# A change to a kernel

A Trainium2 kernel in Tile. Each change is traced through the code before it is run; then its result is given, and at the end why.

## The inputs

From the reference program:

~~~python
kernel_name = 'mk_recurrent_d1_jaxref_r2_9564ea'
_drawn_inputs = setup_inputs
def setup_inputs(seed: int=0):
    np.random.seed(seed)
    _w = jnp.asarray
    def _L0_attn_setup():
        import jax, jax.numpy as jnp
        import numpy as np
        D_MODEL = 1024
        N_HEADS = 16
        HEAD_DIM = D_MODEL // N_HEADS
        SCALE = HEAD_DIM ** (-0.5)
        key = jax.random.key(seed)
        ks = jax.random.split(key, 9)
        B, L, D = (4, 2048, D_MODEL)
        s = 1.0 / np.sqrt(D)
        inp = {'x': jax.random.normal(ks[0], (B, L, D), dtype=jnp.float32)}
        inp['Wq'] = jax.random.normal(ks[1], (D, D), dtype=jnp.float32) * s
        inp['bq'] = jnp.zeros((D,), dtype=jnp.float32)
        inp['Wk'] = jax.random.normal(ks[2], (D, D), dtype=jnp.float32) * s
        inp['bk'] = jnp.zeros((D,), dtype=jnp.float32)
        inp['Wv'] = jax.random.normal(ks[3], (D, D), dtype=jnp.float32) * s
        inp['bv'] = jnp.zeros((D,), dtype=jnp.float32)
        inp['Wo'] = jax.random.normal(ks[4], (D, D), dtype=jnp.float32) * s
        inp['bo'] = jnp.zeros((D,), dtype=jnp.float32)
        return inp
    _L0_attn_in = _L0_attn_setup()
    def _L0_ffn_setup():
        import jax, jax.numpy as jnp
        import numpy as np
        E = 8
        K = 2
        CAP = 256
        H = 1024
        F = 4096
        key = jax.random.key(seed)
        ks = jax.random.split(key, 6)
        inp = {'hidden_states': jax.random.normal(ks[0], (2, 512, H), jnp.float32), 'router_w': jax.random.normal(ks[1], (E, H), jnp.float32) * (0.01 / np.sqrt(H)), 'w1': jax.random.normal(ks[2], (F, H), jnp.float32) * (1.0 / np.sqrt(H)), 'b1': jax.random.normal(ks[3], (F,), jnp.float32) * 0.01, 'w2': jax.random.normal(ks[4], (H, F), jnp.float32) * (1.0 / np.sqrt(F)), 'b2': jax.random.normal(ks[5], (H,), jnp.float32) * 0.01}
        return inp
    _L0_ffn_in = _L0_ffn_setup()
    _d = {'L0_attn_x': _L0_attn_in['x'], 'L0_attn_Wq': _L0_attn_in['Wq'], 'L0_attn_bq': _L0_attn_in['bq'], 'L0_attn_Wk': _L0_attn_in['Wk'], 'L0_attn_bk': _L0_attn_in['bk'], 'L0_attn_Wv': _L0_attn_in['Wv'], 'L0_attn_bv': _L0_attn_in['bv'], 'L0_attn_Wo': _L0_attn_in['Wo'], 'L0_attn_bo': _L0_attn_in['bo'], 'L0_ffn_router_w': _L0_ffn_in['router_w'], 'L0_ffn_w1': _L0_ffn_in['w1'], 'L0_ffn_b1': _L0_ffn_in['b1'], 'L0_ffn_w2': _L0_ffn_in['w2'], 'L0_ffn_b2': _L0_ffn_in['b2']}
    _x0 = _d['L0_attn_x']
    _d['L0_attn_x'] = jax.random.normal(jax.random.fold_in(jax.random.key(seed), 1), (4, 1024, 1024), dtype=_x0.dtype)
    del _x0
    return _d
def setup_inputs(seed=0):
    import zlib
    import numpy as np
    out = dict(_drawn_inputs(seed))
    spreads = {'L0_attn_bq': (0.0, 0.432),
     'L0_attn_bk': (0.0, 0.333),
     'L0_attn_bv': (0.0, 0.1),
     'L0_attn_bo': (0.0, 2.0)}
    factors = {'L0_ffn_b1': 8.0, 'L0_ffn_b2': 8.0}
    for name, (base, spread) in spreads.items():
        noise = np.random.default_rng([zlib.crc32(name.encode()), seed]).standard_normal(out[name].shape)
        drawn = base * np.exp(spread * noise) if base else spread * noise
        out[name] = jnp.asarray(drawn.astype(out[name].dtype))
    for name, factor in factors.items():
        out[name] = (out[name] * factor).astype(out[name].dtype)
    return out
~~~

## The kernel

This version passes the check below. Lines that stand in the diff are not repeated here, as marked.

~~~python
from contextlib import ExitStack
import concourse.bass as bass
import concourse.tile as tile
from concourse import bass_isa, mybir
from concourse._compat import with_exitstack
from concourse.masks import make_identity, make_upper_triangular
F32 = mybir.dt.float32
F32R = mybir.dt.float32r
BF16 = mybir.dt.bfloat16
I32 = mybir.dt.int32
AF = mybir.ActivationFunctionType
ALU = mybir.AluOpType
AX = mybir.AxisListType
PSUM = bass.MemoryType.PSUM
DRAM = bass.MemoryType.DRAM
P = 128
NT = 4096
D = 1024
NF = 4096
# ... lines 20 to 32 stand in the diff
    tc: tile.TileContext,
    x: bass.AP,
    wq: bass.AP,
    wk: bass.AP,
    wv: bass.AP,
    wo: bass.AP,
    w1: bass.AP,
    w2: bass.AP,
    rw: bass.AP,
    bias: bass.AP,
    out: bass.AP,
):
    nc = tc.nc
    cp = ctx.enter_context(tc.tile_pool(name="const", bufs=1))
    big = ctx.enter_context(tc.tile_pool(name="big", bufs=1))
    wp = ctx.enter_context(tc.tile_pool(name="wp", bufs=3))
    tp = ctx.enter_context(tc.tile_pool(name="tp", bufs=2))
    dp = ctx.enter_context(tc.tile_pool(name="dp", bufs=1, space=DRAM))
    mmp = ctx.enter_context(tc.tile_pool(name="mmp", bufs=4, space=PSUM))
    trp = ctx.enter_context(tc.tile_pool(name="trp", bufs=2, space=PSUM))
    kvs = dp.tile([NT, D], F32, name="kvs")
    lst = dp.tile([NT, 2], I32, name="lst")
    ident = cp.tile([P, P], F32, name="ident")
    make_identity(nc, ident)
    tri = cp.tile([P, P], BF16, name="tri")
    make_upper_triangular(nc, tri, val=1.0, diag=True)
    ones_b = cp.tile([P, P], BF16, name="ones_b")
# ... lines 60 to 66 stand in the diff
        ssum, ident[: 2 * NE, 0:NE], ident[: 2 * NE, NE : 2 * NE], ALU.add
    )
    bs = cp.tile([P, 5 * DC + NF // P], F32, name="bs")
    nc.scalar.dma_start(bs, bias)
    bq, bk, bv, bo, b2 = (bs[:, i * DC : (i + 1) * DC] for i in range(5))
    b1 = bs[:, 5 * DC :]
    rw_raw = cp.tile([P, DC, NE], F32, name="rw_raw")
    nc.scalar.dma_start(rw_raw, rw)
    rws = cp.tile([P, DC, P], F32R, name="rws")
    nc.gpsimd.memset(rws.bitcast(F32), 0.0)
    nc.scalar.copy(rws[:, :, 0:NE], rw_raw)
    nc.vector.tensor_tensor(
        rws[:, :, NE : 2 * NE], rw_raw, rws[:, :, 0:NE].bitcast(F32), ALU.subtract
# ... lines 80 to 106 stand in the diff
            nc.vector.bn_stats(st[:, h], xin[:, h * 512 : (h + 1) * 512])
        mv = tp.tile([P, 2], F32, tag="mv", name=f"mv_{n}")
        nc.vector.bn_aggr(mv, st)
# ... lines 110 to 116 stand in the diff
        nc.vector.tensor_tensor(r, r, t, ALU.mult)
        xn = tp.tile([P, D], F32, tag="xn", name=f"xn_{n}")
        nc.vector.tensor_scalar(xn, xin, mv[:, 0:1], r, ALU.subtract, ALU.mult)
        return xn
    def transposed(src, n):
        pt = trp.tile([P, DC, P], F32, tag="tr", name=f"pt_{n}")
# ... lines 123 to 160 stand in the diff
        ex = tp.tile([P, BT], F32, tag="t512", bufs=5, name=f"ex_{n}")[:, :w]
        nc.vector.tensor_scalar(ex, kb, 0.0, None, ALU.min)
# ... lines 163 to 332 stand in the diff
            in_=src,
# ... lines 334 to 391 stand in the diff
                nc.vector.tensor_tensor(h[:, 1, f], ge, h[:, 0, f].bitcast(F32), ALU.subtract)
                step()
# ... lines 394 to 402 stand in the diff
                        cx, ph, (D // 16) ** -0.5, cx, ALU.mult, ALU.mult
                    )
                    nc.vector.tensor_copy(ct[:, 0, e], cx)
                    nc.vector.tensor_tensor(
                        ct[:, 1, e], cx, ct[:, 0, e].bitcast(F32), ALU.subtract
# ... lines 408 to 420 stand in the diff
                    nc.vector.tensor_tensor(y[:, e], ps, y[:, e], ALU.add)
                if q == NQ - 1:
                    nc.vector.tensor_tensor(y[:, e], y[:, e], cw, ALU.mult)
# ... lines 424 to 441 stand in the diff
    def pieces(w):
        o, i = w.shape
        return np.ascontiguousarray(
            w.reshape(o // P, P, i // P, P).transpose(0, 3, 2, 1)
        )
    def columns(b):
        return b.reshape(-1, P).T
    w2 = a["L0_ffn_w2"]
    return {
        "x": np.ascontiguousarray(a["L0_attn_x"].reshape(NT, D)),
        "wq": pieces(a["L0_attn_Wq"]),
        "wk": pieces(a["L0_attn_Wk"]),
        "wv": pieces(a["L0_attn_Wv"]),
        "wo": pieces(a["L0_attn_Wo"]),
        "w1": pieces(a["L0_ffn_w1"]),
        "w2": np.stack([pieces(w2[:, q * D : (q + 1) * D]) for q in range(NQ)]),
        "rw": np.ascontiguousarray(
            a["L0_ffn_router_w"].reshape(NE, DC, P).transpose(2, 1, 0)
        ),
        "bias": np.ascontiguousarray(
            np.concatenate(
                [
                    columns(a[n])
                    for n in (
                        "L0_attn_bq", "L0_attn_bk", "L0_attn_bv", "L0_attn_bo",
                        "L0_ffn_b2", "L0_ffn_b1",
                    )
                ],
                axis=1,
            )
        ),
    }
def kernel(**inputs):
    import numpy as np
    import concourse.bacc as bacc
    from concourse.bass_utils import run_bass_kernel_spmd
    arrays = _laid_out(**{k: np.asarray(v) for k, v in inputs.items()})
    nc = bacc.Bacc("TRN2", target_bir_lowering=False, num_devices=1)
    args = [
        nc.dram_tensor(f"in_{n}", arrays[n].shape, mybir.dt.from_np(arrays[n].dtype), kind="ExternalInput").ap()
        for n in _INS
    ]
    out = nc.dram_tensor("out_0", (NT, D), F32, kind="ExternalOutput").ap()
    with tile.TileContext(nc) as tc:
        kernel_body(tc, *args, out)
    r = run_bass_kernel_spmd(nc, [{f"in_{n}": arrays[n] for n in _INS}], core_ids=[0])
    return r.results[0]["out_0"].reshape(NT // L, L, D)
~~~

## The check

Each version is built for the chip and then run in the instruction-level simulator with its race detector on. The run must end, and the outputs must be finite and agree with the reference within bounds. A version can fail by a data race, a semaphore race, a deadlock, NaN or inf, wrong values, a read of memory that it has not written, or a refusal by the build. The simulator fills memory that was never written with NaN and refuses most reads of bytes that still belong to an earlier tile. Tile gives a tile its slot at its first write; tiles of one tag take their slots in the order in which the code first writes them, while other ready work may be reordered; a deadlock over slots is found when the kernel is built.

## Change 1, to the kernel above

~~~diff
--- before.py
+++ after.py
@@ -20,13 +20,16 @@
 NE = 8
 CAP = 256
 NSEL = NE * CAP
+HEAD = NSEL + CAP
 L = 1024
 BT = 512
+HALF = BT // 2
 NJ = BT // P
 DC = D // P
 NQ = 4
 NC = NT // P
 EPS = 1e-5
+AHEAD = 2
 @with_exitstack
 def kernel_body(
     ctx: ExitStack,
@@ -60,7 +63,7 @@
     nc.gpsimd.memset(ones_b, 1.0)
     ones = cp.tile([P, BT], F32, name="ones")
     nc.gpsimd.memset(ones, 1.0)
-    mhalf = cp.tile([P, NJ], F32, name="mhalf")
+    mhalf = cp.tile([P, 1], F32, name="mhalf")
     nc.gpsimd.memset(mhalf, -0.5)
     ssum = cp.tile([2 * NE, NE], F32, name="ssum")
     nc.gpsimd.tensor_tensor(
@@ -80,27 +83,57 @@
     )
     lg = cp.tile([P, NE, NC], F32, name="lg")
     carry = cp.tile([P, DC], F32, name="carry")
-    lastf = cp.tile([P, 1], F32, name="lastf")
-    lasti = cp.tile([P, 1], I32, name="lasti")
-    def piece(src, n):
-        wr = wp.tile([P, DC, P], F32, tag="wr", name=f"wr_{n}")
+    leasti = cp.tile([P, 1], I32, name="leasti")
+    zero = cp.tile([P, P], F32, name="zero")
+    nc.gpsimd.memset(zero, 0.0)
+    def load_piece(pool, src, n):
+        wr = pool.tile([P, DC, P], F32, tag="wr", name=f"wr_{n}")
         nc.sync.dma_start(wr, src)
-        ws = wp.tile([P, 2, DC, P], F32R, tag="ws", name=f"ws_{n}")
-        nc.scalar.copy(ws[:, 0], wr)
-        nc.vector.tensor_tensor(ws[:, 1], wr, ws[:, 0].bitcast(F32), ALU.subtract)
+        return wr
+    def split_piece(pool, wr, n):
+        ws = pool.tile([P, 2, DC, P], F32R, tag="ws", name=f"ws_{n}")
+        split((ws[:, 0], ws[:, 1]), wr)
         return ws
-    def products(ps, ws, mv, first, last, c0=0, c1=BT):
+    class Stream:
+        def __init__(self, pool, srcs, name):
+            self.pool, self.srcs, self.name = pool, srcs, name
+            self.loaded, self.split, self.used = [], [], 0
+        def load(self, upto):
+            while len(self.loaded) < min(upto, len(self.srcs)):
+                n = f"{self.name}{len(self.loaded)}"
+                self.loaded.append(load_piece(self.pool, self.srcs[len(self.loaded)], n))
+        def next(self):
+            i = self.used
+            self.used += 1
+            while len(self.split) < min(i + AHEAD, len(self.srcs)):
+                j = len(self.split)
+                self.load(j + 1)
+                self.split.append(split_piece(self.pool, self.loaded[j], f"{self.name}{j}"))
+            self.load(i + AHEAD + 2)
+            return self.split[i]
+    def products(ps, ws, mv, c0=0, c1=BT):
         for k in range(DC):
-            nc.tensor.matmul(
-                ps, ws[:, 0, k], mv[:, 0, k, c0:c1], start=first and k == 0, stop=False
-            )
+            nc.tensor.matmul(ps, ws[:, 0, k], mv[:, 0, k, c0:c1], start=k == 0, stop=False)
             nc.tensor.matmul(ps, ws[:, 0, k], mv[:, 1, k, c0:c1], start=False, stop=False)
-            nc.tensor.matmul(
-                ps, ws[:, 1, k], mv[:, 0, k, c0:c1], start=False, stop=last and k == DC - 1
-            )
+            nc.tensor.matmul(ps, ws[:, 1, k], mv[:, 0, k, c0:c1], start=False, stop=k == DC - 1)
     def split(dst, src):
         nc.scalar.copy(dst[0], src)
         nc.vector.tensor_tensor(dst[1], src, dst[0].bitcast(F32), ALU.subtract)
+    tasks = []
+    def put(items):
+        steps = {}
+        for i, stages in enumerate(items):
+            for k, stage in enumerate(stages):
+                if stage:
+                    steps.setdefault(i + k, []).insert(0, stage)
+        tasks.extend(steps.get(i, []) for i in range(max(steps) + 1))
+    def step():
+        if tasks:
+            for t in tasks.pop(0):
+                t()
+    def finish():
+        while tasks:
+            step()
     def norm_rows(xin, n):
         st = tp.tile([P, 2, 6], F32, tag="st", name=f"st_{n}")
         for h in range(2):
@@ -110,7 +143,7 @@
         ve = tp.tile([P, 1], F32, tag="ve", name=f"ve_{n}")
         nc.vector.tensor_scalar(ve, mv[:, 1:2], EPS, None, ALU.add)
         r = tp.tile([P, 1], F32, tag="r", name=f"r_{n}")
-        nc.gpsimd.tensor_tensor(r, ve, mhalf[:, 0:1], ALU.pow)
+        nc.gpsimd.tensor_tensor(r, ve, mhalf, ALU.pow)
         t = tp.tile([P, 1], F32, tag="nt", name=f"nt_{n}")
         nc.vector.scalar_tensor_tensor(t, r, r, ve, ALU.mult, ALU.mult)
         nc.vector.tensor_scalar(t, t, -0.5, 1.5, ALU.mult, ALU.add)
@@ -123,38 +156,53 @@
         for k in range(DC):
             nc.tensor.transpose(pt[:, k], src[:, k * P : (k + 1) * P], ident)
         return pt
-    def prep(xt, xin, j, n):
-        pt = transposed(norm_rows(xin, n), n)
-        cols = slice(j * P, (j + 1) * P)
-        split((xt[:, 0, :, cols], xt[:, 1, :, cols]), pt)
-    def load_rows(b, j):
-        xin = tp.tile([P, D], F32, tag="xin", bufs=3, name=f"xin_{b}_{j}")
+    def prep_item(load, xt, j, n):
+        t = {}
+        def rows():
+            t["x"], t["store"] = load()
+        def norm():
+            if t["store"] is not None:
+                nc.sync.dma_start(t["store"], t["x"])
+            t["n"] = norm_rows(t["x"], n)
+        def turn():
+            pt = transposed(t["n"], n)
+            cols = slice(j * P, (j + 1) * P)
+            split((xt[:, 0, :, cols], xt[:, 1, :, cols]), pt)
+        return [rows, norm, turn]
+    def load_rows(b, j, store):
+        xin = tp.tile([P, D], F32, tag="xin", bufs=3, name=f"xin_{b}_{j}_{store}")
         r0 = b * BT + j * P
         nc.sync.dma_start(xin, x[r0 : r0 + P, :])
-        nc.scalar.dma_start(out[r0 : r0 + P, :], xin)
-        return xin
-    def router(xt, b):
-        pl = mmp.tile([P, BT], F32, tag="mm", name=f"pl_{b}")
+        return xin, out[r0 : r0 + P, :] if store else None
+    def router(xt, b, j0, j1):
+        w = (j1 - j0) * P
+        cols = slice(j0 * P, j1 * P)
+        pl = mmp.tile([P, BT], F32, tag="mm", name=f"pl_{b}_{j0}")[:, :w]
         for k in range(DC):
             for h in range(2):
                 nc.tensor.matmul(
-                    pl, rws[:, k], xt[:, h, k], start=k == 0 and h == 0, stop=k == DC - 1 and h == 1
+                    pl, rws[:, k], xt[:, h, k, cols],
+                    start=k == 0 and h == 0, stop=k == DC - 1 and h == 1,
                 )
-        lt = tp.tile([2 * NE, BT], F32, tag="t512", bufs=5, name=f"lt_{b}")
-        nc.scalar.copy(lt, pl[: 2 * NE])
-        pr = mmp.tile([P, NJ, NE], F32, tag="mm", name=f"pr_{b}")
-        for j in range(NJ):
-            nc.tensor.matmul(pr[:, j], lt[:, j * P : (j + 1) * P], ssum, start=True, stop=True)
-        nc.vector.tensor_copy(
-            lg[:, :, b * NJ : (b + 1) * NJ], pr.rearrange("p j e -> p e j")
-        )
-    def prep_tasks(xt, b, route=True):
-        def one(j):
-            prep(xt, load_rows(b, j), j, f"{b}_{j}")
-        tasks = [lambda j=j: one(j) for j in range(NJ)]
-        if route:
-            tasks.append(lambda: router(xt, b))
-        return tasks
+        lt = tp.tile([2 * NE, BT], F32, tag="t512", bufs=5, name=f"lt_{b}_{j0}")
+        nc.scalar.copy(lt[:, :w], pl[: 2 * NE])
+        def total():
+            pr = mmp.tile([P, NJ, NE], F32, tag="mm", name=f"pr_{b}_{j0}")
+            for j in range(j1 - j0):
+                nc.tensor.matmul(pr[:, j], lt[:, j * P : (j + 1) * P], ssum, start=True, stop=True)
+            nc.vector.tensor_copy(
+                lg[:, :, b * NJ + j0 : b * NJ + j1],
+                pr[:, : j1 - j0].rearrange("p j e -> p e j"),
+            )
+        return total
+    def prep_items(xt, b, j0=0, j1=NJ, store=True):
+        t = {}
+        def logits():
+            t["total"] = router(xt, b, j0, j1)
+        items = [
+            prep_item(lambda j=j: load_rows(b, j, store), xt, j, f"{b}_{j}") for j in range(j0, j1)
+        ]
+        return items + [[None, None, None, logits, lambda: t["total"]()]]
     def elu1(ps, bcol, n, w):
         kb = tp.tile([P, BT], F32, tag="t512", bufs=5, name=f"kb_{n}")[:, :w]
         nc.scalar.activation(kb, ps, AF.Identity, bias=bcol)
@@ -163,170 +211,156 @@
         nc.scalar.activation(ex, ex, AF.Exp)
         nc.vector.scalar_tensor_tensor(kb, kb, 1.0, ex, ALU.add, ALU.max)
         return kb
-    def kv_chunk(xt, b, e, c0, c1, wks, wvs):
-        n = f"{b}_{e}_{c0}"
+    stores = []
+    def store_sums():
+        while stores:
+            stores.pop(0)()
+    def kv_block(xt, b, c0, c1, stream):
         w = c1 - c0
-        pk = mmp.tile([P, BT], F32, tag="mm", name=f"pk_{n}")[:, :w]
-        products(pk, wks, xt, True, True, c0, c1)
-        ph = elu1(pk, bk[:, e : e + 1], n, w)
-        pv = mmp.tile([P, BT], F32, tag="mm", name=f"pv_{n}")[:, :w]
-        products(pv, wvs, xt, True, True, c0, c1)
-        nc.vector.scalar_tensor_tensor(ph, pv, bv[:, e : e + 1], ph, ALU.add, ALU.mult)
-        ks = tp.tile([P, BT], F32, tag="t512", bufs=5, name=f"ks_{n}")[:, :w]
-        fresh = (b * BT + c0) % L == 0
-        nc.vector.tensor_tensor_scan(
-            ks, ones[:, :w], ph, 0.0 if fresh else carry[:, e : e + 1], ALU.mult, ALU.add
-        )
-        nc.gpsimd.tensor_copy(carry[:, e : e + 1], ks[:, w - 1 : w])
         nj = w // P
-        pt = trp.tile([P, DC, P], F32, tag="tr", name=f"pks_{n}")[:, :nj]
-        for j in range(nj):
-            nc.tensor.transpose(pt[:, j], ks[:, j * P : (j + 1) * P], ident)
-        sg = tp.tile([P, NJ, P], F32, tag="t512", bufs=5, name=f"sg_{n}")[:, :nj]
-        nc.scalar.copy(sg, pt)
         r0 = b * BT + c0
-        nc.scalar.dma_start(
-            kvs[r0 : r0 + w, e * P : (e + 1) * P].rearrange("(j p) e -> p j e", p=P), sg
-        )
-    def kv_block(xt, b, c0, c1, tasks):
-        tasks = list(tasks)
         for e in range(DC):
-            wks = piece(wk[e], f"k{b}_{c0}_{e}")
-            wvs = piece(wv[e], f"v{b}_{c0}_{e}")
-            kv_chunk(xt, b, e, c0, c1, wks, wvs)
-            for _ in range(2):
-                if tasks:
-                    tasks.pop(0)()
-        for t in tasks:
-            t()
-    def routing(rp):
+            n = f"{b}_{e}_{c0}"
+            pk = mmp.tile([P, BT], F32, tag="mm", name=f"pk_{n}")[:, :w]
+            products(pk, stream.next(), xt, c0, c1)
+            store_sums()
+            ph = elu1(pk, bk[:, e : e + 1], n, w)
+            step()
+            pv = mmp.tile([P, BT], F32, tag="mm", name=f"pv_{n}")[:, :w]
+            products(pv, stream.next(), xt, c0, c1)
+            nc.vector.scalar_tensor_tensor(ph, pv, bv[:, e : e + 1], ph, ALU.add, ALU.mult)
+            ks = tp.tile([P, BT], F32, tag="t512", bufs=5, name=f"ks_{n}")[:, :w]
+            nc.vector.tensor_tensor_scan(
+                ks, ones[:, :w], ph, 0.0 if r0 % L == 0 else carry[:, e : e + 1],
+                ALU.mult, ALU.add,
+            )
+            nc.gpsimd.tensor_copy(carry[:, e : e + 1], ks[:, w - 1 : w])
+            def store(ks=ks, n=n, e=e):
+                pt = trp.tile([P, DC, P], F32, tag="tr", name=f"pks_{n}")[:, :nj]
+                for j in range(nj):
+                    nc.tensor.transpose(pt[:, j], ks[:, j * P : (j + 1) * P], ident)
+                sg = tp.tile([P, NJ, P], F32, tag="t512", bufs=5, name=f"sg_{n}")[:, :nj]
+                nc.scalar.copy(sg, pt)
+                nc.scalar.dma_start(
+                    kvs[r0 : r0 + w, e * P : (e + 1) * P].rearrange("(j p) e -> p j e", p=P), sg
+                )
+            stores.append(store)
+            step()
+    def routing(rp, ncol):
         def t3(name, dt=F32):
-            return rp.tile([P, NE, NC], dt, name=name)
+            return rp.tile([P, NE, ncol], dt, name=f"{name}_{ncol}")
+        def t2(name, dt=F32):
+            return rp.tile([P, ncol], dt, name=f"{name}_{ncol}")
         def over_e(a):
             return a.rearrange("p e c -> p c e")
         def wide(a):
-            return a.unsqueeze(1).to_broadcast([P, NE, NC])
+            return a.unsqueeze(1).to_broadcast([P, NE, ncol])
+        w = NE * 2 * ncol
+        lgs = lg[:, :, :ncol]
+        ex = t3("exl")
+        z = t2("z")
+        tid_i = t2("tid_i", I32)
+        tid = t2("tid")
+        oh = rp.tile([P, NE, 2, ncol], BF16, name=f"oh_{ncol}")
+        ohf = oh.rearrange("p e k c -> p (e k c)")
+        keep_on = rp.tile([P, NE, 2 * ncol], F32, name=f"keep_on_{ncol}")
         rank = t3("rank")
-        nc.gpsimd.iota(
-            rank, pattern=[[-1, NE], [0, NC]], base=NE, channel_multiplier=0,
-            allow_small_or_imprecise_dtypes=True,
-        )
-        tid_i = rp.tile([P, NC], I32, name="tid_i")
-        nc.gpsimd.iota(tid_i, pattern=[[P, NC]], base=0, channel_multiplier=1)
-        tid = rp.tile([P, NC], F32, name="tid")
-        nc.gpsimd.tensor_copy(tid, tid_i)
-        keep_on = rp.tile([P, NE, 2 * NC], F32, name="keep_on")
-        nc.gpsimd.memset(keep_on, 1.0)
-        nc.gpsimd.memset(keep_on[:, :, 0:1], 0.0)
-        oh = rp.tile([P, NE, 2, NC], BF16, name="oh")
-        m1 = rp.tile([P, NC], F32, name="m1")
-        mx = rp.tile([P, NC], F32, name="mx")
-        key = t3("key")
-        lg2 = t3("lg2")
-        for k in range(2):
-            src = lg if k == 0 else lg2
-            top = m1 if k == 0 else mx
-            nc.vector.tensor_reduce(top, over_e(src), AX.X, ALU.max)
-            nc.vector.tensor_tensor(key, src, wide(top), ALU.is_equal)
-            nc.vector.tensor_tensor(key, key, rank, ALU.mult)
-            km = rp.tile([P, NC], F32, name=f"km{k}")
-            nc.vector.tensor_reduce(km, over_e(key), AX.X, ALU.max)
-            nc.vector.tensor_tensor(oh[:, :, k], key, wide(km), ALU.is_equal)
-            if k == 0:
-                nc.vector.scalar_tensor_tensor(
-                    lg2, oh[:, :, 0], -3.0e38, lg, ALU.mult, ALU.add
-                )
-        ex = t3("exl")
-        nc.vector.tensor_tensor(ex, lg, wide(m1), ALU.subtract)
-        nc.scalar.activation(ex, ex, AF.Exp)
-        z = rp.tile([P, NC], F32, name="z")
-        nc.vector.tensor_reduce(z, over_e(ex), AX.X, ALU.add)
-        nc.vector.reciprocal(z, z)
-        ohf = oh.rearrange("p e k c -> p (e k c)")
-        pp = mmp.tile([P, 512], F32, tag="mm", name="pp")
-        nc.tensor.matmul(pp, tri, ohf, start=True, stop=True)
-        pa = mmp.tile([P, 512], F32, tag="mm", name="pa")
-        nc.tensor.matmul(pa, ones_b, ohf, start=True, stop=True)
-        inc = rp.tile([P, 512], F32, name="inc")
-        nc.vector.tensor_tensor_scan(
-            inc, keep_on.rearrange("p e c -> p (e c)"), pa, 0.0, ALU.mult, ALU.add
-        )
-        nc.vector.tensor_tensor(inc, inc, pa, ALU.subtract)
-        nc.vector.tensor_tensor(inc, inc, pp, ALU.add)
-        nc.vector.scalar_tensor_tensor(inc, inc, float(CAP), ohf, ALU.is_le, ALU.mult)
-        kept = inc.rearrange("p (e k c) -> p e k c", e=NE, k=2)
-        sel = rp.tile([P, NC], F32, name="sel")
-        nc.vector.tensor_reduce(sel, kept.rearrange("p e k c -> p c e k"), AX.XY, ALU.max)
-        kw = rp.tile([P, NE, 2, NC], F32, name="kw")
-        for k in range(2):
-            nc.vector.tensor_tensor(kw[:, :, k], kept[:, :, k], ex, ALU.mult)
-        cw = rp.tile([P, NC], F32, name="cw")
-        nc.vector.tensor_reduce(cw, kw.rearrange("p e k c -> p c e k"), AX.XY, ALU.add)
-        row = rp.tile([P, NC, 2], I32, name="row")
-        nc.vector.tensor_tensor(row.bitcast(F32)[:, :, 1], cw, z, ALU.mult)
-        nc.vector.tensor_copy(row[:, :, 0], tid_i)
-        selb = rp.tile([P, NC], BF16, name="selb")
-        nc.vector.tensor_copy(selb, sel)
-        p2 = mmp.tile([P, 2, NC], F32, tag="mm", name="p2")
-        nc.tensor.matmul(p2[:, 0], tri, selb, start=True, stop=True)
-        nc.tensor.matmul(p2[:, 1], ones_b, selb, start=True, stop=True)
-        it = rp.tile([P, NC], F32, name="it")
-        nc.vector.tensor_tensor_scan(it, ones[:, :NC], p2[:, 1], 0.0, ALU.mult, ALU.add)
-        at = rp.tile([P, NC], F32, name="at")
-        nc.vector.tensor_tensor(at, it, p2[:, 1], ALU.subtract)
-        nc.vector.tensor_tensor(at, at, p2[:, 0], ALU.add)
-        un = rp.tile([P, NC], F32, name="un")
-        nc.vector.tensor_tensor(un, tid, at, ALU.subtract)
-        nc.vector.tensor_scalar(un, un, it[:, NC - 1 : NC], None, ALU.add)
-        nc.vector.scalar_tensor_tensor(at, at, -1.0, un, ALU.add, ALU.subtract)
-        nc.vector.tensor_tensor(at, at, sel, ALU.mult)
-        nc.vector.tensor_tensor(at, at, un, ALU.add)
-        slot = rp.tile([P, NC], I32, name="slot")
-        nc.vector.tensor_copy(slot, at)
-        nc.vector.tensor_tensor(tid, tid, sel, ALU.mult)
-        lm = rp.tile([P, 1], F32, name="lm")
-        nc.vector.tensor_reduce(lm, tid, AX.X, ALU.max)
-        nc.gpsimd.partition_all_reduce(lastf, lm, P, bass_isa.ReduceOp.max)
-        nc.vector.tensor_copy(lasti, lastf)
-        for c in range(NC):
+        row = rp.tile([P, ncol, 2], I32, name=f"row_{ncol}")
+        slot = t2("slot", I32)
+        def constants():
+            nc.gpsimd.iota(
+                rank, pattern=[[-1, NE], [0, ncol]], base=NE, channel_multiplier=0,
+                allow_small_or_imprecise_dtypes=True,
+            )
+            nc.gpsimd.iota(tid_i, pattern=[[P, ncol]], base=0, channel_multiplier=1)
+            nc.gpsimd.tensor_copy(tid, tid_i)
+            nc.gpsimd.memset(keep_on, 1.0)
+            nc.gpsimd.memset(keep_on[:, :, 0:1], 0.0)
+        def best():
+            m1, mx = t2("m1"), t2("mx")
+            key, lg2 = t3("key"), t3("lg2")
+            for k in range(2):
+                src = lgs if k == 0 else lg2
+                top = m1 if k == 0 else mx
+                nc.vector.tensor_reduce(top, over_e(src), AX.X, ALU.max)
+                nc.vector.tensor_tensor(key, src, wide(top), ALU.is_equal)
+                nc.vector.tensor_tensor(key, key, rank, ALU.mult)
+                km = t2(f"km{k}")
+                nc.vector.tensor_reduce(km, over_e(key), AX.X, ALU.max)
+                nc.vector.tensor_tensor(oh[:, :, k], key, wide(km), ALU.is_equal)
+                if k == 0:
+                    nc.vector.scalar_tensor_tensor(
+                        lg2, oh[:, :, 0], -3.0e38, lgs, ALU.mult, ALU.add
+                    )
+            nc.vector.tensor_tensor(ex, lgs, wide(m1), ALU.subtract)
+            nc.scalar.activation(ex, ex, AF.Exp)
+            nc.vector.tensor_reduce(z, over_e(ex), AX.X, ALU.add)
+            nc.vector.reciprocal(z, z)
+        sel, selb = t2("sel"), t2("selb", BF16)
+        def places():
+            pp = mmp.tile([P, 512], F32, tag="mm", name=f"pp_{ncol}")[:, :w]
+            nc.tensor.matmul(pp, tri, ohf, start=True, stop=True)
+            pa = mmp.tile([P, 512], F32, tag="mm", name=f"pa_{ncol}")[:, :w]
+            nc.tensor.matmul(pa, ones_b, ohf, start=True, stop=True)
+            cnt = rp.tile([P, NE], F32, name=f"cnt_{ncol}")
+            nc.vector.tensor_reduce(
+                cnt, pa.rearrange("p (e k c) -> p e k c", e=NE, k=2)[:, :, 0], AX.X, ALU.add
+            )
+            nc.vector.tensor_reduce(leasti, cnt, AX.X, ALU.min)
+            inc = rp.tile([P, w], F32, name=f"inc_{ncol}")
+            nc.vector.tensor_tensor_scan(
+                inc, keep_on.rearrange("p e c -> p (e c)"), pa, 0.0, ALU.mult, ALU.add
+            )
+            nc.vector.tensor_tensor(inc, inc, pa, ALU.subtract)
+            nc.vector.tensor_tensor(inc, inc, pp, ALU.add)
+            nc.vector.scalar_tensor_tensor(inc, inc, float(CAP), ohf, ALU.is_le, ALU.mult)
+            kept = inc.rearrange("p (e k c) -> p e k c", e=NE, k=2)
+            nc.vector.tensor_reduce(sel, kept.rearrange("p e k c -> p c e k"), AX.XY, ALU.max)
+            nc.vector.tensor_copy(selb, sel)
+            kw = rp.tile([P, NE, 2, ncol], F32, name=f"kw_{ncol}")
+            for k in range(2):
+                nc.vector.tensor_tensor(kw[:, :, k], kept[:, :, k], ex, ALU.mult)
+            cw = t2("cw")
+            nc.vector.tensor_reduce(cw, kw.rearrange("p e k c -> p c e k"), AX.XY, ALU.add)
+            nc.vector.tensor_tensor(row.bitcast(F32)[:, :, 1], cw, z, ALU.mult)
+            nc.vector.tensor_copy(row[:, :, 0], tid_i)
+        def slots():
+            p2 = mmp.tile([P, 2, ncol], F32, tag="mm", name=f"p2_{ncol}")
+            nc.tensor.matmul(p2[:, 0], tri, selb, start=True, stop=True)
+            nc.tensor.matmul(p2[:, 1], ones_b, selb, start=True, stop=True)
+            it, at, un = t2("it"), t2("at"), t2("un")
+            nc.vector.tensor_tensor_scan(it, ones[:, :ncol], p2[:, 1], 0.0, ALU.mult, ALU.add)
+            nc.vector.tensor_tensor(at, it, p2[:, 1], ALU.subtract)
+            nc.vector.tensor_tensor(at, at, p2[:, 0], ALU.add)
+            nc.vector.tensor_tensor(un, tid, at, ALU.subtract)
+            nc.vector.tensor_scalar(un, un, it[:, ncol - 1 : ncol], None, ALU.add)
+            nc.vector.scalar_tensor_tensor(at, at, -1.0, un, ALU.add, ALU.subtract)
+            nc.vector.tensor_tensor(at, at, sel, ALU.mult)
+            nc.vector.tensor_tensor(at, at, un, ALU.add)
+            nc.vector.tensor_copy(slot, at)
+        def scatter(c):
             nc.gpsimd.indirect_dma_start(
                 out=lst,
                 out_offset=bass.IndirectOffsetOnAxis(ap=slot[:, c : c + 1], axis=0),
                 in_=row[:, c],
                 in_offset=None,
             )
+        def scatters():
+            for c in range(ncol):
+                scatter(c)
+        return [constants, best, places, slots, scatters]
     def new_xt(n):
         return big.tile([P, 2, DC, BT], F32R, tag="xt", bufs=2, name=f"xt_{n}")
     def new_hc(n):
         return big.tile([P, 2, DC, BT], F32R, tag="hc", bufs=1, name=f"hc_{n}")
-    with tc.tile_pool(name="rp", bufs=1) as rp:
-        xt = new_xt("0")
-        for t in prep_tasks(xt, 0):
-            t()
-        for b in range(8):
-            tasks = []
-            nxt = None
-            if b < 7:
-                nxt = new_xt(f"{b + 1}")
-                tasks += prep_tasks(nxt, b + 1)
-            else:
-                tasks += [lambda: routing(rp)]
-            kv_block(xt, b, 0, BT, tasks)
-            xt = nxt
-    sp = ctx.enter_context(tc.tile_pool(name="sp", bufs=1))
-    def sel_index(s):
-        it = tp.tile([P, NJ, 2], I32, tag="it", name=f"it_{s}")
-        nc.sync.dma_start(
+    def new_it(s):
+        return tp.tile([P, NJ, 2], I32, tag="it", name=f"it_{s}")
+    def load_it(it, s):
+        nc.gpsimd.dma_start(
             it, lst[s * BT : (s + 1) * BT, :].rearrange("(j p) w -> p j w", p=P)
         )
-        kf = tp.tile([P, NJ], F32, tag="kf", name=f"kf_{s}")
-        nc.vector.tensor_copy(kf, it[:, :, 0])
-        nc.vector.tensor_scalar(kf, kf, lastf, None, ALU.min)
-        ki = tp.tile([P, NJ], I32, tag="ki", name=f"ki_{s}")
-        nc.vector.tensor_copy(ki, kf)
-        return it, ki
-    def gather(src, idx, tag, bufs, n):
-        g = tp.tile([P, D], F32, tag=tag, bufs=bufs, name=f"g_{n}")
+    def gather(src, idx, n):
+        g = tp.tile([P, D], F32, tag="xin", bufs=3, name=f"g_{n}")
         nc.gpsimd.indirect_dma_start(
             out=g,
             out_offset=None,
@@ -334,58 +368,125 @@
             in_offset=bass.IndirectOffsetOnAxis(ap=idx, axis=0),
         )
         return g
-    def sel_prep_tasks(xt, it, s):
-        def one(j):
-            xin = gather(x, it[:, j, 0:1], "xin", 3, f"x_{s}_{j}")
-            prep(xt, xin, j, f"s{s}_{j}")
-        return [lambda j=j: one(j) for j in range(NJ)]
-    def kv_tasks(kvt, ki, s):
-        def one(j):
-            kg = gather(kvs, ki[:, j : j + 1], "xin", 3, f"k_{s}_{j}")
-            pt = transposed(kg, f"k_{s}_{j}")
+    def sel_prep_items(xt, it, s, n):
+        return [
+            prep_item(
+                lambda j=j: (gather(x, it[:, j, 0:1], f"x{n}_{s}_{j}"), None), xt, j, f"s{n}{s}_{j}"
+            )
+            for j in range(NJ)
+        ]
+    def kv_items(kvt, it, s):
+        t = {}
+        def fetch(j):
+            t[j] = gather(kvs, it[:, j, 0:1], f"k_{s}_{j}")
+        def turn(j):
+            pt = transposed(t[j], f"k_{s}_{j}")
             nc.scalar.copy(kvt[:, :, j * P : (j + 1) * P], pt)
-        return [lambda j=j: one(j) for j in range(NJ)]
-    def out_tasks(y, it, s):
-        def one(j):
-            xr = gather(x, it[:, j, 0:1], "xin", 3, f"r_{s}_{j}")
+        return [[lambda j=j: fetch(j), None, lambda j=j: turn(j)] for j in range(NJ)]
+    def out_items(y, it, s):
+        t = {}
+        def fetch(j):
+            t[j] = gather(x, it[:, j, 0:1], f"r_{s}_{j}")
+        def turn(j):
             pt = trp.tile([P, DC, P], F32, tag="tr", name=f"po_{s}_{j}")
             for k in range(DC):
                 nc.tensor.transpose(pt[:, k], y[:, k, j * P : (j + 1) * P], ident)
             ot = tp.tile([P, D], F32, tag="xn", name=f"ot_{s}_{j}")
-            nc.vector.tensor_tensor(ot, xr, pt.rearrange("p k e -> p (k e)"), ALU.add)
+            nc.vector.tensor_tensor(ot, t[j], pt.rearrange("p k e -> p (k e)"), ALU.add)
             nc.gpsimd.indirect_dma_start(
                 out=out,
                 out_offset=bass.IndirectOffsetOnAxis(ap=it[:, j, 0:1], axis=0),
                 in_=ot,
                 in_offset=None,
             )
-        return [lambda j=j: one(j) for j in range(NJ)]
+        return [[lambda j=j: fetch(j), lambda j=j: turn(j)] for j in range(NJ)]
+    def kv_srcs(blocks):
+        return [w[e] for _ in range(blocks) for e in range(DC) for w in (wk, wv)]
     nblk = NSEL // BT
-    it, ki = sel_index(0)
-    xt = new_xt("s0")
-    for t in sel_prep_tasks(xt, it, 0):
-        t()
-    tasks = []
-    def step():
-        if tasks:
-            tasks.pop(0)()
+    nhead = HEAD // BT
+    chead = HEAD % BT
+    srcs = kv_srcs(nhead + 1)
+    for s in range(nblk):
+        for q in range(NQ):
+            srcs += [w1[q * DC + f] for f in range(DC)]
+            if q == NQ - 1:
+                srcs += [wq[e] for e in range(DC)]
+            srcs += [w2[q, e] for e in range(DC)]
+        srcs += [wo[e] for e in range(DC)]
+    stream = Stream(wp, srcs, "w")
+    def fill_out(r0):
+        nc.gpsimd.dma_start(out[r0 : r0 + P, :], x[r0 : r0 + P, :])
+    def fill_kvs(r0):
+        nc.gpsimd.dma_start(
+            kvs[r0 : r0 + P, :].rearrange("p (m w) -> p m w", w=P),
+            zero.unsqueeze(1).to_broadcast([P, DC, P]),
+        )
+    rest = range(HEAD, NT, P)
+    with tc.tile_pool(name="rp", bufs=1) as rp:
+        xt = new_xt("0")
+        put(prep_items(xt, 0)[:NJ])
+        finish()
+        xh = None
+        for b in range(nhead):
+            if b == 0:
+                put([[lambda: router(xt, 0, 0, NJ)()]])
+            if b < nhead - 1:
+                nxt = new_xt(f"{b + 1}")
+                put(prep_items(nxt, b + 1))
+            if b == 0:
+                put([[lambda r0=r0: fill_out(r0)] for r0 in rest])
+            if b == 1:
+                put([[lambda r0=r0: fill_kvs(r0)] for r0 in rest])
+            if b == nhead - 2:
+                xh = new_hc("h")
+                put(prep_items(xh, nhead, 0, chead // P))
+            if b == nhead - 1:
+                put([[f] for f in routing(rp, HEAD // P)])
+            kv_block(xt, b, 0, BT, stream)
+            if b < nhead - 1:
+                xt = nxt
+        finish()
+    it = new_it(0)
+    xs = new_xt("s0")
+    load_it(it, 0)
+    put(sel_prep_items(xs, it, 0, "a"))
+    kv_block(xh, nhead, 0, chead, stream)
+    store_sums()
+    finish()
+    least = nc.values_load(leasti[0:1, 0:1], min_val=0, max_val=NT)
+    with tc.If(least < CAP):
+        with tc.tile_pool(name="gp", bufs=2) as gp:
+            more = Stream(gp, kv_srcs(NT // BT - nhead), "g")
+            for b in range(nhead, NT // BT):
+                c0 = chead if b == nhead else 0
+                put(prep_items(xh, b, c0 // P, NJ, store=False))
+                finish()
+                kv_block(xh, b, c0, BT, more)
+            store_sums()
+        with tc.tile_pool(name="rg", bufs=1) as rg:
+            for f in routing(rg, NC):
+                f()
+        load_it(it, 0)
+        put(sel_prep_items(xs, it, 0, "b"))
+        finish()
+    xt = xs
+    sp = ctx.enter_context(tc.tile_pool(name="sp", bufs=1))
     for s in range(nblk):
         cb = sp.tile([P, BT, 2], I32, tag="cb", name=f"cb_{s}")
-        nc.sync.dma_start(
+        nc.gpsimd.dma_start(
             cb.rearrange("p t w -> p (t w)"),
             lst[s * BT : (s + 1) * BT, :].rearrange("t w -> (t w)").partition_broadcast(P),
         )
         cw = cb.bitcast(F32)[:, :, 1]
         kvt = sp.tile([P, DC, BT], F32, tag="kvt", name=f"kvt_{s}")
-        tasks += kv_tasks(kvt, ki, s)
+        put(kv_items(kvt, it, s))
         y = sp.tile([P, DC, BT], F32, tag="y", name=f"y_{s}")
         for q in range(NQ):
             h = new_hc(f"{s}_{q}")
             for f in range(DC):
                 fc = q * DC + f
-                ws = piece(w1[fc], f"a{s}_{fc}")
                 ps = mmp.tile([P, BT], F32, tag="mm", name=f"p1_{s}_{fc}")
-                products(ps, ws, xt, True, True)
+                products(ps, stream.next(), xt)
                 ge = tp.tile([P, BT], F32, tag="t512", bufs=5, name=f"ge_{s}_{fc}")
                 nc.scalar.activation(ge, ps, AF.Gelu, bias=b1[:, fc : fc + 1])
                 nc.vector.tensor_copy(h[:, 0, f], ge)
@@ -394,9 +495,8 @@
             if q == NQ - 1:
                 ct = new_xt(f"c{s}")
                 for e in range(DC):
-                    ws = piece(wq[e], f"q{s}_{e}")
                     ps = mmp.tile([P, BT], F32, tag="mm", name=f"pq_{s}_{e}")
-                    products(ps, ws, xt, True, True)
+                    products(ps, stream.next(), xt)
                     ph = elu1(ps, bq[:, e : e + 1], f"q{s}_{e}", BT)
                     cx = kvt[:, e]
                     nc.vector.scalar_tensor_tensor(
@@ -408,13 +508,13 @@
                     )
                     step()
                 if s + 1 < nblk:
-                    it_n, ki_n = sel_index(s + 1)
+                    it_n = new_it(s + 1)
+                    load_it(it_n, s + 1)
                     xt_n = new_xt(f"s{s + 1}")
-                    tasks += sel_prep_tasks(xt_n, it_n, s + 1)
+                    put(sel_prep_items(xt_n, it_n, s + 1, "a"))
             for e in range(DC):
-                ws = piece(w2[q, e], f"b{s}_{q}_{e}")
                 ps = mmp.tile([P, BT], F32, tag="mm", name=f"p2_{s}_{q}_{e}")
-                products(ps, ws, h, True, True)
+                products(ps, stream.next(), h)
                 if q == 0:
                     nc.scalar.activation(y[:, e], ps, AF.Identity, bias=b2[:, e : e + 1])
                 else:
@@ -424,18 +524,17 @@
                     nc.scalar.activation(y[:, e], y[:, e], AF.Silu)
                 step()
         for e in range(DC):
-            ws = piece(wo[e], f"o{s}_{e}")
             ps = mmp.tile([P, BT], F32, tag="mm", name=f"po_{s}_{e}")
-            products(ps, ws, ct, True, True)
+            products(ps, stream.next(), ct)
             nc.vector.scalar_tensor_tensor(
                 y[:, e], ps, bo[:, e : e + 1], y[:, e], ALU.add, ALU.mult
             )
             step()
-        tasks += out_tasks(y, it, s)
+        finish()
+        put(out_items(y, it, s))
         if s + 1 < nblk:
-            it, ki, xt = it_n, ki_n, xt_n
-    while tasks:
-        step()
+            it, xt = it_n, xt_n
+    finish()
 _INS = ["x", "wq", "wk", "wv", "wo", "w1", "w2", "rw", "bias"]
 def _laid_out(**a):
     import numpy as np
~~~

### Trace

1. The hunks, in the diff's order:
 - Constants: `HEAD = NSEL + CAP`, `HALF`, `AHEAD = 2`.
 - `mhalf` becomes [P, 1]. `leasti` and `zero` replace `lastf` and `lasti`.
 - `piece` becomes `load_piece`, `split_piece` and the class `Stream`, on tags `wr` and `ws` with 3 slots each in pool `wp`.
 - `products` loses `first` and `last`. `put`, `step` and `finish` form a task queue.
 - `prep` becomes the three-stage `prep_item`; `router` returns `total`; `prep_items` staggers them.
 - `kv_block` takes a stream, defers the transposes through `stores` and calls `step()`.
 - `routing` takes `ncol` and returns five stages.
 - The main loop runs only `nhead` full blocks plus a part block in `xh`; the remaining rows of `out` and `kvs` are filled by DMA; a guarded block does the rest.
 - The selected phase uses `load_it`, `kv_items`, `out_items` and the stream.

2. Numbers. NSEL = 8·256 = 2048 and HEAD = 2304. `nhead = HEAD // BT` = 4 and `chead` = 256. `rest = range(2304, 4096, 128)` has 1792/128 = 14 entries. `nblk` = 4.

3. Name order: `split_piece` calls `split`, which is defined below it. Both are closures of the body and the first call comes much later, so the name is bound. `mhalf` as [P, 1] matches `r` and `ve`, both [P, 1]. `leasti` is written in `places` by `tensor_reduce(leasti, cnt, AX.X, ALU.min)`, before `values_load` is traced after a `finish()`.

4. Stream slots. `next` for i = 0 splits pieces 0 and 1, then loads up to 4, so pieces 2 and 3 are loaded. `wr_3` shares the slot of `wr_0`, whose readers (the two halves of `split`) are already in the code. For i = 1 piece 2 is split and piece 4 is loaded into the slot of `wr_1`, already split. For a middle i, split reaches i+1 and loaded reaches i+3; at most two loaded pieces are unsplit, in 3 slots. `ws_{i+1}` reuses the slot of `ws_{i-2}`, whose products are already issued. At the end `min(..., len(self.srcs))` bounds both loops. The `ws` and `wr` rotation holds.

5. Accumulation: `start=k == 0` on the first of 24 products and `stop` on the last, one bank per `mm` tile (512 fp32 = 2 KiB). This agrees with the rule on `first_mm` in the Trainium skill (PSUM — Partial Sum Buffer): the first matmul of a group clears the bits and the rest accumulate. Closed.

6. How many queue entries does each `put` add? `steps` is keyed by i + k and the range runs to the maximum key.
 - `prep_items` with 4 rows: items 0 to 3 have three stages, keys 0 to 5. Item 4 is `[None, None, None, logits, total]`, with keys 7 and 8. That makes 9 entries, with the writes of `xt` (`turn`) in entries 2, 3, 4 and 5.
 - `prep_items(xh, nhead, 0, chead // P)`: two rows, then item 2 with keys 5 and 6. That makes 7 entries.
 - The router alone: 1 entry. `fill_out` over `rest`: 14 entries. `fill_kvs`: 14 entries. `routing`: 5 entries.

7. How many does each `kv_block` take? The loop `for e in range(DC)` has one `step()` after `elu1` and one after `stores.append(store)`. DC = 8, so 16. A `step()` does one `tasks.pop(0)`. There is no `finish()` inside `for b in range(nhead)`; in that `with` one stands before the loop and one after it. The old `kv_block` had `for t in tasks: t()` at its end, which drained whatever was left; it is removed.

8. Block b = 0. The queue is empty after the first `finish()`. It gets 1 + 9 + 14 = 24. Sixteen are taken: the router, the 9 entries for `xt_1`, and 6 fills. 8 fills of `out` stay. `xt_1` is complete, and b = 1 may read it.

9. Block b = 1. The queue holds 8, and gets 9 for `xt_2` and 14 for `fill_kvs`: 31. Sixteen are taken: 8 fills, then entries 0 to 7 of the `xt_2` preparation. Entries 2 to 5 are among them, so all four column groups of `xt_2` are written. Left: the `total` entry and 14 `fill_kvs`, which is 15.

10. Block b = 2. It reads `xt_2`, complete. The queue holds 15 and gets 9 for `xt_3` (2 < 3) and 7 for `xh`: 31. Sixteen are taken: `total`, 14 fills, and one entry of the `xt_3` preparation, entry 0, which is only `rows` for j = 0 and loads `xin`. No `turn` has run. Left: 8 + 7 = 15. Then `xt = nxt` makes `xt_3` current.

11. Block b = 3. Routing's 5 entries go behind the 15. `kv_block(xt, 3, 0, BT, stream)` starts at e = 0 with `products(pk, stream.next(), xt, c0, c1)`, which reads `mv[:, 0, k, 0:512]` and `mv[:, 1, k, 0:512]` of `xt_3`. Does anything write `xt_3` before this? The only writer is `split((xt[:, 0, :, cols], ...), pt)` in `turn`, and the first is entry 2. Entry 1 runs at the first `step()`, after these matmuls, and entry 2 at the second, after the `pv` matmuls. Entries 3, 4 and 5 come during e = 1 and the first half of e = 2. So all matmuls of e = 0 read a tile that has no write before them in the code, and those of e = 1 read columns not yet written. Tile derives dependencies from the traced order, so it cannot order these reads behind the later writes.

12. What bytes are these? Tag `xt` has 2 slots and `xt_3` gets one only at its first write. At the read it has no bytes of its own: either it is unwritten, or the slot is still an earlier tile's (`xt_1` or `xt_2`). This is a read of memory never written under that name, independent of the schedule.

13. Remaining places, briefly. The `xh` preparation and routing follow in order, and the loop's closing `finish()` drains them before `kv_block(xh, ...)`; the two columns of `lg` for `xh` precede `best`. The deferred `store` holds `ks` in one of 5 `t512` slots across one `products`; its `sg` comes before the next `kb`, so the rotation stays in order. `fill_out` and the final scatter both touch `out`, with the fills traced first. None of these gives a fault that comes before step 11.

14. Forecast: the certain fault is the read of `xt_3` by block 3's first matmuls, as 14 + 14 filler entries push its preparation past the 16 steps of block 2. It should be met as a read of a tile not written, whether when built or simulated. A classification by the build as a refusal or a slot deadlock is the lesser possibility.

Verdict before the run: it reads memory that it has not written, or goes out of bounds (chance of passing: 4 in 100).

### Result

The version read memory that it had not written, or went out of bounds.

~~~text
RuntimeError: Attempt to read data for sbuf tensor xt_3_1794 (id: 240) accessed memory that's potentially conflicting with
  - xt_1_228 (line 353, id: 48)
~~~

## Trying a fix

Steps 10 to 12 found it: xt_3_1794 is read while two-slot tag xt still holds bytes of xt_1_228, its line 353 presumably new_xt. Block 2 inherits 15 entries, so its 16 steps leave every turn of xt_3 queued. The repair must remove at least four entries ahead of them.

~~~diff
--- before.py
+++ after.py
@@ -437,5 +437,5 @@
                 put([[lambda r0=r0: fill_out(r0)] for r0 in rest])
             if b == 1:
-                put([[lambda r0=r0: fill_kvs(r0)] for r0 in rest])
+                put([[lambda r0=r0: (fill_kvs(r0), fill_kvs(r0 + P))] for r0 in rest[::2]])
             if b == nhead - 2:
                 xh = new_hc("h")
~~~

Pairing turns 14 fill_kvs entries into 7 and still covers all rows to 4096. Block 1 leaves 8 entries; block 2 clears them and runs entries 0 to 7 of xt_3, including turns 2 to 5. Block 3 then has 8 + 5 = 13 entries for 16 steps, with logits before routing. No tile is added. The remaining risk is a hidden fault in the guarded block or the selected phase, whose printed rotations and queue counts come out in order. Chance of passing: 84 in 100.

The patched version passed the check.

The run confirms that the patched version, not run on a chip, passes the check. The patch cures the fault: every `turn` of `xt_3` precedes block 3 in code order. "must remove at least four entries" is false: entry 5 stood 21st in block 2's queue, so without a drain at least five had to go. Given up is one `fill_kvs` per step. The order still rests on the counts.

## Why change 1 failed

The deciding rule comes from the code and the message: the bytes of a tile that a matmul reads must be written through that tile, in code order, before the read. In the old kernel each `kv_block` got at most 5 tasks of its own against 16 pops, so none was left over; `for t in tasks: t()` at the end of `kv_block` would have drained any that were.

A chip would be harmed: the matmuls would take other data than block 3's rows, giving wrong `kvs` sums (not run).

The trace in hindsight. The forecast was right, by the real cause. Steps 7 to 11 decided it and hold. Step 12 left open whether the bytes were unwritten or an earlier tile's, `xt_1` or `xt_2`; the message settles it as `xt_1`. Step 14's doubt about a build refusal or slot deadlock is settled too: the reported error is a read of conflicting memory. The patched version's pass bears out the count, since it changes only how many entries the `fill_kvs` calls take.

To carry over. When a change spreads preparation over a shared task queue and drops the drain at the end of each block, count the entries queued against the steps taken, block by block with leftovers carried. Check that every write whose bytes a read needs is popped before that read is issued.
